# A change to a kernel

A Trainium2 kernel in raw Bass. Each change is traced through the code before it is run; then its result is given, and at the end why.

## The inputs

The reference program's inputs, by name, type and shape:

~~~text
x: float32 [2708, 256]
adj: float32 [2708, 2708]
L0_gnn_weight: float32 [256, 256]
L0_gnn_weight_u: float32 [4, 64, 1]
L0_gnn_weight_v: float32 [4, 64, 1]
L0_gnn_bias: float32 [1, 256]
L0_gnn_proj_w: float32 [256, 256]
L0_gnn_proj_b: float32 [256]
L0_ffn_gate_w: float32 [256, 16]
L0_ffn_gate_b: float32 [16]
L0_ffn_w1: float32 [16, 256, 512]
L0_ffn_b1: float32 [16, 512]
L0_ffn_w2: float32 [16, 512, 256]
L0_ffn_b2: float32 [16, 256]
L0_ffn_gamma: float32 [256]
L0_ffn_beta: float32 [256]
L1_gnn_Wqkv: float32 [256, 768]
L1_gnn_bqkv: float32 [768]
L1_gnn_Wout: float32 [256, 256]
L1_gnn_bout: float32 [256]
L1_gnn_graph_bias: float32 [1, 1, 1]
L1_ffn_ln_w: float32 [256]
L1_ffn_ln_b: float32 [256]
L1_ffn_W: float32 [256, 256]
L1_ffn_b: float32 [256]
~~~

## The kernel

This version passes the check below. Parts that the changes do not touch are left out, as marked.

~~~python
from contextlib import ExitStack
import concourse.bass as bass
from concourse import mybir
ALU = mybir.AluOpType
ACT = mybir.ActivationFunctionType
AX = mybir.AxisListType
F32 = mybir.dt.float32
F16 = mybir.dt.float16
BF16 = mybir.dt.bfloat16
U32 = mybir.dt.uint32
I32 = mybir.dt.int32
P = 128
N = 2708
D = 256
KD = D // P
NT = -(-N // P)
LAST = N - P
OVER = P * NT - N
H, HD = 4, 64
VW = HD + 1
NPAIR = NT // 2
BATCHES = [(a, min(a + 3, NPAIR)) for a in range(0, NPAIR, 3)]
GRP = 4
NG = -(-NT // GRP)
E, F, TOPK = 16, 512, 2
FB = F // P
XTILES = (TOPK * NT * P + E * (P - 1)) // P + 1
XTILES += XTILES % 2
# ... lines 29 to 34 stand in the diff
MASKED = -1e9
class Phase:
    def __init__(self, nc, name):
# ... lines 38 to 47 left out
    def sb(self, name, shape, dt=F32):
        return self.ctx.enter_context(self.nc.sbuf_tensor(f"{self.name}_{name}", shape, dt))
    def ps(self, name, shape, dt=F32):
        return self.ctx.enter_context(self.nc.psum_tensor(f"{self.name}_{name}", shape, dt))
# ... lines 52 to 54 left out
    def sems(self, names):
        return [self.sem(n) for n in names.split()]
# ... lines 57 to 83 left out
def first_adj(sp, io, adj, adj_in):
    for b in range(2):
        sp.dma_start(adj[:, b, :], io["adj"][b * P:(b + 1) * P, :]).then_inc(adj_in[b], 16)
def slot_pairs(eng, body):
    with eng.Fori(0, NPAIR - 1) as i:
# ... lines 89 to 92 left out
def slot_moments(dve, x, st, mom, stats, folded, moments, arrived=None):
    for k, (a, end) in enumerate(BATCHES):
        if arrived:
            dve.wait_ge(*arrived[k])
        with dve.Fori(2 * a, 2 * end) as t:
            dve.bn_stats(st[:, bass.ds(t, 1), :], x[:, bass.ds(t, 1), :]).then_inc(stats, 1)
        dve.wait_ge(stats, 2 * end)
        row_moments(dve, st, mom, 2 * a, 2 * end, folded, 3 * k).then_inc(moments, 1)
def slot_deviation(pool, t, mom, rs, neg_half, moments, chain, inv):
    for k, (a, end) in enumerate(BATCHES):
        if t == 2 * a:
            pool.wait_ge(moments, k + 1)
# ... lines 105 to 112 stand in the diff
        pwt = ph.sb("pwt", [P, KD, KD, P])
        uv = ph.sb("uv", [P, 2, D])
        prod = ph.sb("prod", [P, 2, KD, D])
# ... lines 116 to 126 stand in the diff
        xn = ph.sb("xn", [P, 2, D])
        xt = ph.sb("xt", [P, 2, KD, P])
        pt = ph.ps("pt", [P, 2, 512])
        pf = ph.ps("pf", [P, 2, 512])
        pv = ph.ps("pv", [P, 2, 512])
# ... lines 132 to 140 stand in the diff
        block = ph.block()
        @block.sync
        def _(sp):
# ... lines 144 to 146 left out
            for k, (a, end) in enumerate(BATCHES):
                s0, s1 = 2 * a, min(2 * end, NT - 1)
                sp.dma_start(X[:, s0:s1, :], io["x"][P * s0:P * s1, :].rearrange("(t p) d -> p t d", p=P)
                             ).then_inc(x_in[k], 16)
            sp.dma_start(X[:, NT - 1, :], io["x"][LAST:N, :]).then_inc(x_in[-1], 16)
            sp.dma_start(pw[:, :, :], io["L0_gnn_proj_w"].rearrange("(k p) o -> p k o", p=P)).then_inc(w_in, 16)
            sp.dma_start(bias[:, 0, :], io["L0_gnn_bias"].to_broadcast([P, D])).then_inc(w_in, 16)
            sp.dma_start(bias[:, 1, :], bcast_rows(io["L0_gnn_proj_b"], P)).then_inc(w_in, 16)
            first_adj(sp, io, keep["ADJ0"], keep["adj_in"])
            sp.wait_ge(cleared, 2)
            sp.dma_start(keep["XD"].rearrange("(j p) d -> p j d", p=P),
                         zeros[:, :].rearrange("p (a d) -> p a d", a=1).to_broadcast([P, XTILES, D])
                         ).then_inc(xd_zero, 16)
            sp.wait_ge(xd_zero, 16)
        @block.gpsimd
        def _(pool):
            pool.memset(ident[:, :], 0.0).then_inc(cleared, 1)
# ... lines 164 to 170 stand in the diff
            pool.affine_select(out=rows_kept[:, :], in_=rows_kept[:, :], compare_op=ALU.is_ge, fill=0.0,
                               base=-OVER, pattern=[[0, 1]], channel_multiplier=1).then_inc(consts, 1)
            pool.wait_ge(w_in, 48)
            pool.tensor_tensor(bias[:, 2, :], bias[:, 0, :], bias[:, 1, :], ALU.add).then_inc(bsum, 1)
            pool.wait_ge(bsum, 1)
            def normal(i, b):
                t = i * 2 + b
                slot_deviation(pool, t, mom, rs, neg_half, moments, pchain, inv)
                if some(i):
                    pool.wait_ge(turned[b], i)
                xs = X[:, bass.ds(t, 1), :]
                standard_rows(pool, xn[:, b:b + 1, :], xs, rs, t).then_inc(xn_done[b], 1)
                pool.wait_ge(xn_done[b], i + 1)
# ... lines 184 to 200 stand in the diff
            dve.memset(V[:, :, :, HD:VW], 1.0)
            dve.wait_ge(uv_in, 48)
            for j in range(2):
                for k in range(KD):
                    dve.tensor_tensor(prod[:, j, k, :], w[:, k, 0:D], uv[:, j, :], ALU.mult).then_inc(prods, 1)
            dve.wait_ge(prods, 5)
            for j in range(2):
                dve.tensor_reduce(wuv[:, j, :, :], prod[:, j, :, :].rearrange("p k (h o) -> p k h o", h=H),
                                  AX.X, ALU.add).then_inc(prods, 1)
            dve.wait_ge(prods, 7)
            for j in range(2):
# ... lines 212 to 222 stand in the diff
                t = i * 2 + b
                dve.wait_ge(v_mm[b], i + 1)
                dve.tensor_copy(V[:, bass.ds(t, 1), :, 0:HD],
                                pv[:, b:b + 1, 0:D].rearrange("p a (h o) -> p a h o", h=H)).then_inc(v_out[b], 1)
                dve.tensor_copy(F12[:, bass.ds(t, 1), :], pv[:, b:b + 1, D:D + 2 * H]).then_inc(v_out[b], 1)
                dve.wait_ge(p_mm[b], i + 1)
                dve.wait_ge(biased[b], i + 1)
                xs = X[:, bass.ds(t, 1), :]
                dve.tensor_tensor(xs, pp[:, b:b + 1, 0:D], xs, ALU.add).then_inc(x_out[b], 1)
            slot_pairs(dve, results)
            for b in range(2):
                dve.wait_ge(v_out[b], 2 * NPAIR)
# ... lines 235 to 249 stand in the diff
            pe.wait_ge(w_in, 48)
            pe.wait_ge(consts, 1)
            for k in range(KD):
                for j in range(KD):
                    mm = pe.transpose(pf[:, 0, (k * KD + j) * P:(k * KD + j + 1) * P],
                                      pw[:, j, k * P:(k + 1) * P], ident[:, :])
# ... lines 256 to 258 left out
            def turn(i, b):
# ... lines 260 to 262 left out
                for k in range(KD):
                    mm = pe.transpose(pt[:, b, k * P:(k + 1) * P], xn[:, b, k * P:(k + 1) * P], ident[:, :])
                mm.then_inc(turned[b], 1)
            def product(i, b):
# ... lines 267 to 275 left out
                for k in range(KD):
                    mm = pe.matmul(pp[:, b, 0:D], xt[:, b, k, :], pwt[:, k, :, :],
                                   start=(k == 0), stop=(k == KD - 1))
                mm.then_inc(p_mm[b], 1)
            turn(0, 0)
            def pair(i):
                turn(i, 1)
                product(i, 0)
                turn(i + 1, 0)
                product(i, 1)
            pair(0)
            with pe.Fori(1, NPAIR - 1) as i:
                pair(i)
            turn(NPAIR - 1, 1)
            product(NPAIR - 1, 0)
            product(NPAIR - 1, 1)
            pe.wait_ge(sel_done, 1)
            pe.wait_ge(split, 5)
            for b in range(2):
# ... lines 295 to 308 stand in the diff
            act.copy(pwt[:, :, :, :], pf[:, 0, :]).then_inc(pwt_sb, 1)
            act.wait_ge(pwt_sb, 1)
            def turned_out(i, b):
                act.wait_ge(turned[b], i + 1)
                act.copy(xt[:, b, :, :], pt[:, b, 0:D]).then_inc(xt_done[b], 1)
            turned_out(0, 0)
            with act.Fori(0, NPAIR - 1) as i:
# ... lines 316 to 322 stand in the diff
    i = i + n // (2 * H)
# ... lines 324 to 338 stand in the diff
TB = 3
# ... lines 340 to 351 stand in the diff
        rec = ph.sb("rec", [P, 2, H])
        ot = ph.sb("ot", [P, P])
# ... lines 354 to 369 stand in the diff
        def chunk(unit, c):
            i, b, h = unit
            k = (b * H + h) * NC + c
            return k % 2, i * (H * NC) + (k // 2 + 1)
        def uses(unit, g):
            i, b, h = unit
            return i * (2 * H * NG // TB) + ((b * H + h) * (NG // TB) + g // TB + 1)
        def pairs(unit):
# ... lines 378 to 384 stand in the diff
            i, b, h = unit
# ... lines 386 to 393 stand in the diff
            with sp.Fori(1, NPAIR - 1) as i:
                for b in range(2):
                    sp.wait_ge(masked[H - 1], i * 2 + (b - 1))
                    sp.dma_start(adj[:, b, :], io["adj"][bass.ds((i * 2 + b) * P, P), :]).then_inc(adj_in[b], 16)
            for b in range(2):
                sp.wait_ge(masked[H - 1], (NPAIR - 1) * 2 + b - 1)
                row = (NT - 2) * P if b == 0 else LAST
                sp.dma_start(adj[:, b, :], io["adj"][row:row + P, :]).then_inc(adj_in[b], 16)
        @block.gpsimd
        def _(pool):
            def tile(i, b):
                pool.wait_ge(adj_in[b], i * 16 + 16)
# ... lines 406 to 412 stand in the diff
                    pool.wait_ge(off_done[b], i * parts + (k + 1))
                    pool.nop(nofuse=True)
                    pool.tensor_tensor(adj[:, b, cols], adj[:, b, cols], off[:, b, cols],
                                       ALU.subtract).then_inc(adj_done[b], 1)
            with pool.Fori(0, NPAIR) as i:
                for b in range(2):
# ... lines 419 to 478 stand in the diff
                    dve.wait_ge(adj_done[b], i * parts + parts)
                for c in range(NC):
# ... lines 481 to 499 stand in the diff
                dve.wait_ge(back, pairs(unit))
                dve.wait_ge(rec_done, pairs(unit))
                for s in range(2):
                    cols = slice((h0 + s) * HD, (h0 + s + 1) * HD)
                    xs = X[:, bass.ds(i * 2 + b, 1), cols]
                    op = dve.scalar_tensor_tensor(xs, po[:, P + s * HD:P + (s + 1) * HD].rearrange(
# ... lines 506 to 532 stand in the diff
                i, b, h = unit
                c0, cn = CHUNKS[c]
# ... lines 535 to 547 stand in the diff
                i, b, h = unit
                pe.wait_ge(exp_done[h], tiles(unit))
                for g in groups:
                    if some(uses(unit, g) - 1):
                        pe.wait_ge(copied[BANKS[g]], uses(unit, g) - 1)
                    j0, end = group(g)
# ... lines 554 to 568 stand in the diff
                        mm = pe.matmul(po[s * HD:(s + 1) * HD, 0:P], V[:, j, h0 + s, 0:HD], wt[:, h0 // 2, s, j, :],
                                       start=(j == 0), stop=(j == NT - 1))
                if half == 1:
                    mm.then_inc(heads_in, 1)
            def turn_back(unit):
                pe.wait_ge(ot_done, pairs(unit))
                pe.transpose(po[:, P:2 * P], ot[:, :], ident[:, :]).then_inc(back, 1)
# ... lines 576 to 601 stand in the diff
    with Phase(nc, "p1") as ph:
        wqkv = ph.sb("wqkv", [P, KD, 3 * D])
# ... lines 604 to 606 left out
        rows_kept = ph.sb("rows_kept", [P, 1])
# ... lines 608 to 613 left out
        pt = ph.ps("pt", [P, 2, 512])
# ... lines 615 to 617 left out
        (w_in, b_in, scaled, kept0, kept, stats, moments, inv, pchain, folded, doubled, masked) = ph.sems(
            "w_in b_in scaled kept0 kept stats moments inv pchain folded doubled masked")
        xn_done, turned, xt_done, q_mm, k_mm, v_mm, q_full, k_full, high_done, low_done, v_out = (
# ... lines 621 to 648 left out
        def _(dve):
# ... lines 650 to 652 left out
            def results(i, b):
                t = i * 2 + b
                last = isinstance(i, int) and t == NT - 1
                col = LAST if last else t * P
# ... lines 657 to 681 left out
        def _(act):
# ... lines 683 to 694 left out
            def full_out(i, b):
                if some(i * 2):
                    act.wait_ge(low_done[b], i * 2)
                for j, (done, mm, src, scale) in enumerate(((q_full, q_mm, pq, HD ** -0.5),
                                                            (k_full, k_mm, pk, 1.0))):
                    act.wait_ge(mm[b], i + 1)
                    for h in range(H):
                        act.activation(full[:, b, j, h, :], src[:, b, h * P:(h + 1) * P], ACT.Identity,
                                       scale=scale, bias=bqk[:, j, h:h + 1]).then_inc(done[b], 1)
            turned_out(0, 0)
            def pair(i):
                turned_out(i, 1)
                full_out(i, 0)
                turned_out(i + 1, 0)
                full_out(i, 1)
# ... lines 710 to 716 left out
        def _(pe):
            pe.wait_ge(w_in, 16)
            pe.wait_ge(doubled, 8)
            def turn(i, b):
# ... lines 721 to 744 left out
            def pair(i):
                turn(i, 1)
                product(i, 0)
                turn(i + 1, 0)
                product(i, 1)
# ... lines 750 to 755 left out
def chunk_groups(c):
    first, end = c * CT, min(c * CT + CT, NT)
# ... lines 758 to 762 left out
            order += [("turn", hp, 0, c, g) for g in range(len(chunk_groups(c)))]
            if hp == 0 and c == 1:
                order.append(("project",))
            order += [("turn", hp, 1, c, g) for g in range(len(chunk_groups(c)))]
# ... lines 767 to 780 left out
    unit = later((i, b, 2 * hp), -2)
    return unit and (unit[0], unit[1], unit[2] // 2)
def layer1_attention(nc, io, keep, layer1):
    X, V, ident = keep["X"], keep["V"], keep["ident"]
    QT, KH, KL, adj, adj_in = (layer1[n] for n in ("QT", "KH", "KL", "ADJ1", "adj_in"))
    with Phase(nc, "a1") as ph:
        off = ph.sb("off", [P, N])
# ... lines 788 to 790 left out
        mx = ph.sb("mx", [P, H, NC + 1])
        den = ph.sb("den", [P, H, NC])
        tot = ph.sb("tot", [P, 2, H])
        spread = ph.sb("spread", [P, 2, HD])
# ... lines 795 to 801 left out
        off_done, scaled_adj, bias_done, qk_done, biased = (
            ph.sems(f"{n}0 {n}1") for n in "off_done scaled_adj bias_done qk_done biased".split())
        neg_max, exp_done = (ph.sems(" ".join(f"{n}{h}" for h in range(H))) for n in ("neg_max", "exp_done"))
        masked = [ph.sems(" ".join(f"masked{h}{c}" for c in range(NC))) for h in range(H)]
        turned, copied = (ph.sems(" ".join(f"{n}{k}" for k in range(TB))) for n in ("turned", "copied"))
        summed, rec_done, spread_done, heads_in, heads_out, gb_in, w_in = ph.sems(
# ... lines 808 to 811 left out
        def pairs(i, b, hp):
            return i * (2 * HPAIR) + (b * HPAIR + hp + 1)
        def bank(group):
            return GROUPS[group] % TB
        def uses(i, b, group, back=0):
            return i * (2 * ROUNDS) + (b * ROUNDS + GROUPS[group] // TB + 1 - back)
# ... lines 818 to 838 left out
        def _(pool):
            def bias(i, b):
# ... lines 841 to 858 left out
        def _(act):
            def exp_part(unit, c):
                i, b, h = unit
                c0, cn = CHUNKS[c]
                if c == 0:
                    act.wait_ge(neg_max[h], tiles(i, b))
                act.activation(sc[:, h, c0:c0 + cn], sc[:, h, c0:c0 + cn], ACT.Exp, bias=mx[:, h, NC:NC + 1],
                               accum_out=den[:, h, c:c + 1]).then_inc(exp_done[h], 1)
            def pair(i, b, hp):
                ahead = [(unit, c) for k in (2, 3) if (unit := later((i, b, 2 * hp), k)) for c in range(NC)]
                for c in range(NC):
                    for s in range(2):
                        copy_group(act, act.copy, i, b, ("turn", hp, s, c, 0))
                        if c == NC - 1 and s == 1:
                            shares = ("shares", hp)
                            act.wait_ge(turned[bank(shares)], uses(i, b, shares))
                            if pair_before(i, b, hp):
                                act.wait_ge(heads_out, pairs(*pair_before(i, b, hp)))
                            act.copy(share[:, :], tp[:, bank(shares), 0:P]).then_inc(copied[bank(shares)], 1)
                        if ahead:
                            exp_part(*ahead.pop(0))
# ... lines 880 to 884 left out
        def _(dve):
            def score(unit, c):
# ... lines 887 to 891 left out
                    read = ("turn", h // 2, h % 2, c, len(chunk_groups(c)) - 1)
                    dve.wait_ge(turned[bank(read)], uses(before[0], before[1], read))
                c0, cn = CHUNKS[c]
# ... lines 895 to 936 left out
            def pair(i, b, hp):
                unit = (i, b, 2 * hp)
                ahead = [(u, c) for k in (3, 4) if (u := later(unit, k)) for c in range(NC)]
                for c in range(NC):
                    for s in range(2):
                        copy_group(dve, dve.tensor_copy, i, b, ("turn", hp, s, c, 1))
                        if ahead:
                            score(*ahead.pop(0))
                    if c == 0 and pair_before(i, b, hp):
                        heads(*pair_before(i, b, hp))
                    if c == 1:
                        if hp == 0 and later(unit, -H):
                            project(*later(unit, -H)[:2], bank(("project",)))
                        elif hp == 0:
                            dve.wait_ge(turned[bank(("project",))], uses(i, b, ("project",)))
                            dve.tensor_copy(ot[:, 0, 0:1], tp[:, bank(("project",)), 0:1]
                                            ).then_inc(copied[bank(("project",))], 1)
                        reciprocals(i, b, hp)
                    if hp == 1 and later(unit, 2 * H):
                        t = later(unit, 2 * H)
                        if c == 0:
                            off_tile(*t[:2])
                        elif c == 1:
                            scale_tile(*t[:2])
# ... lines 961 to 1010 left out
            def weighted(i, b, hp, c):
                if c == 0 and pair_before(i, b, hp):
                    pe.wait_ge(heads_out, pairs(*pair_before(i, b, hp)))
                for g, (j0, end) in enumerate(chunk_groups(c)):
                    for s in range(2):
                        group = ("turn", hp, s, c, g)
                        pe.wait_ge(copied[bank(group)], uses(i, b, group))
                    for j in range(j0, end):
                        for s in range(2):
                            mm = pe.matmul(po[s * HD:(s + 1) * HD, 0:P], V[:, j, 2 * hp + s, 0:HD],
                                           wt[:, (hp * NC + c) % 2, s, j - c * CT, :],
                                           start=(j == 0), stop=(j == NT - 1))
                if c == NC - 1:
                    mm.then_inc(heads_in, 1)
# ... lines 1025 to 1030 left out
            def pair(i, b, hp):
                unit = (i, b, 2 * hp)
                ahead = [(u, c) for k in (3, 4) if (u := later(unit, k)) for c in range(NC)]
                for c in range(NC):
                    turn(i, b, hp, 0, c)
                    if ahead:
                        scores(*ahead.pop(0))
                    if c == 1 and hp == 0:
                        free_bank(i, b, ("project",))
                        if later(unit, -H):
                            project(*later(unit, -H)[:2], bank(("project",)))
                        else:
                            pe.transpose(tp[:, bank(("project",)), 0:P], ident[:, :], ident[:, :]
                                         ).then_inc(turned[bank(("project",))], 1)
                    turn(i, b, hp, 1, c)
                    if c == NC - 1:
                        shares(i, b, hp)
                    if ahead:
                        scores(*ahead.pop(0))
                    if c:
                        weighted(i, b, hp, c - 1)
                    elif pair_before(i, b, hp):
                        weighted(*pair_before(i, b, hp), NC - 1)
# ... lines 1054 to 1061 left out
def moe_route(nc, io, keep, moe):
    X, ident, neg_half = (keep[n] for n in ("X", "ident", "neg_half"))
    XF, POSI, GW, GD, TE = (moe[n] for n in ("XF", "POSI", "GW", "GD", "TE"))
# ... lines 1065 to 1069 left out
        before = ph.sb("before", [P, P])
# ... lines 1071 to 1077 left out
        lg = ph.sb("lg", [P, 2, NT, E])
# ... lines 1079 to 1091 left out
        pt = ph.ps("pt", [P, 2, 512])
# ... lines 1093 to 1099 left out
        turned, xt_done, g_mm, lg_done = (
            ph.sems(f"{n}0 {n}1") for n in "turned xt_done g_mm lg_done".split())
# ... lines 1102 to 1257 left out
    ident, TE, W1, W2, w_in = keep["ident"], moe["TE"], moe["W1"], moe["W2"], moe["w_in"]
# ... lines 1259 to 1263 left out
        rows = ph.sb("rows", [P, 2, D])
# ... lines 1265 to 1267 left out
        pt = ph.ps("pt", [P, 2, 512])
# ... lines 1269 to 1272 left out
        staged, rows_in, turned, xt_done, hid_mm, hid_done, y_mm, y_done, stored = (
            ph.sems(f"{n}0 {n}1") for n in
            "staged rows_in turned xt_done hid_mm hid_done y_mm y_done stored".split())
# ... lines 1276 to 1323 left out
            def pair(i):
                up(i, 1)
                turn(i + 1, 0)
                down(i, 0)
                up(i + 1, 0)
                turn(i + 1, 1)
                down(i, 1)
# ... lines 1331 to 1353 left out
            def pair(i):
                stage(i + 1, 0)
                y_out(i, 0)
                stage(i + 1, 1)
                y_out(i, 1)
# ... lines 1359 to 1383 left out
def moe_combine(nc, io, keep, moe):
    X, ident, neg_half = (keep[n] for n in ("X", "ident", "neg_half"))
    XF, POSI, GW, GD = (moe[n] for n in ("XF", "POSI", "GW", "GD"))
    NA = TOPK * NT
    with Phase(nc, "m2") as ph:
# ... lines 1389 to 1398 left out
        pt = ph.ps("pt", [P, 2, 512])
# ... lines 1400 to 1402 left out
        gt_ps, gt_sb, b_mm, first, second, third, z_done, zz_done, x_out = (
# ... lines 1404 to 1443 left out
        def _(act):
# ... lines 1445 to 1451 left out
            for t in range(NT):
# ... lines 1453 to 1455 left out
                act.activation(z[:, b, :], XF[:, t, :], ACT.Identity, scale=rs[:, 0, t:t + 1],
                               bias=rs[:, 1, t:t + 1]).then_inc(z_done[b], 1)
        @block.vector
        def _(dve):
            def weigh(i):
                rows = [XF[:, bass.ds(i * 2 + b, 1), :] for b in range(2)]
# ... lines 1462 to 1489 left out
RING = 4
LAG = 3
def layer1_ffn(nc, io, keep):
    X, ident, neg_half = (keep[n] for n in ("X", "ident", "neg_half"))
    with Phase(nc, "f1") as ph:
# ... lines 1495 to 1510 left out
        pt = ph.ps("pt", [P, RING, 512])
# ... lines 1512 to 1517 left out
        turned, yt_done, h_mm, tanh_done, g_done, silu_done, stat_done, y_done, res_done = (
# ... lines 1519 to 1544 left out
        def blend(dve, i, g):
            first = isinstance(i, int) and i == 0
# ... lines 1547 to 1657 left out
        def turn(pe, i, g):
# ... lines 1659 to 1690 left out
        def _(pe):
# ... lines 1692 to 1708 left out
            with pe.Fori(2, ITERS) as i:
# ... lines 1710 to 1713 left out
def build(nc, io):
    with ExitStack() as whole:
        def buffers(ctx, **shapes):
            return {n: ctx.enter_context(nc.sbuf_tensor(n, s[0], s[1] if len(s) > 1 else F32))
                    for n, s in shapes.items()}
        keep = buffers(whole, X=([P, NT, D],), ident=([P, P],), neg_half=([P, NT],))
        for name, rows in (("XD", XTILES * P), ("YD", XTILES * P)):
# ... lines 1721 to 1728 stand in the diff
        with ExitStack() as part:
            moe = buffers(part, XF=([P, NT, D],), POSI=([P, TOPK * NT], U32), GW=([P, TOPK, NT],),
                          GD=([P, NT, E],), TE=([1, XTILES], I32))
            with ExitStack() as weights:
                moe.update(buffers(weights, W1=([P, E, KD, F],), W2=([P, E, FB, D],)),
                           w_in=weights.enter_context(nc.semaphore("expert_weights_in")))
                moe_route(nc, io, keep, moe)
                moe_experts(nc, io, keep, moe)
            moe_combine(nc, io, keep, moe)
        with ExitStack() as part:
            layer1 = buffers(part, V1=([P, NT, H, VW],), QT=([P, H, NT * P], F16), KH=([P, H, N], F16),
                             KL=([P, H, N], F16), ADJ1=([P, 2, N],))
            layer1["adj_in"] = adj_in[2:]
            layer1_prepare(nc, io, {**keep, "V": layer1["V1"]}, layer1)
            layer1_attention(nc, io, {**keep, "V": layer1["V1"]}, layer1)
        layer1_ffn(nc, io, keep)
_INS = ["x", "adj", "L0_gnn_weight", "L0_gnn_weight_u", "L0_gnn_weight_v", "L0_gnn_bias", "L0_gnn_proj_w",
# ... lines 1746 to 1763 left out
~~~

## The check

Each version is built for the chip and then run in the instruction-level simulator with its race detector on. The run must end, and the outputs must be finite and agree with the reference within bounds. A version can fail by a data race, a semaphore race, a deadlock, NaN or inf, wrong values, a read of memory that it has not written, or a refusal by the build. The simulator fills memory that was never written with NaN and refuses most reads of bytes that still belong to an earlier tile.

## Change 1, to the kernel above

~~~diff
--- before.py
+++ after.py
@@ -29,6 +29,8 @@
 ITERS = 30
 EPS = 1e-5
 SLOPE = 0.2
+F1ROW = 32
+F2ROW = 64
 BIG = 3e38
 HUGE = 2.0 ** 63
 FLOOR = -1e37
@@ -105,8 +107,8 @@
             inverse_deviation(pool, mom, rs, neg_half, 2 * a, 2 * end, chain, 3 * k).then_inc(inv, 1)
             pool.wait_ge(inv, k + 1)
 def layer0_prepare(nc, io, keep):
-    X, V, F12, F2S, F1P, IDB, SEL, ident, neg_half = (
-        keep[n] for n in ("X", "V", "F12", "F2S", "F1P", "IDB", "SEL", "ident", "neg_half"))
+    X, V, F2S, FP, ROWS, SEL, HSEL, IDB, ident, neg_half = (
+        keep[n] for n in ("X", "V", "F2S", "FP", "ROWS", "SEL", "HSEL", "IDB", "ident", "neg_half"))
     with Phase(nc, "p0") as ph:
         w = ph.sb("w", [P, KD, D + 2 * H])
         pw = ph.sb("pw", [P, KD, D])
@@ -116,11 +118,12 @@
         wuv = ph.sb("wuv", [P, 2, KD, H])
         bias = ph.sb("bias", [P, 3, D])
         zeros = ph.sb("zeros", [P, D])
+        rows_kept = ph.sb("rows_kept", [P, 1])
         ones = ph.sb("ones", [P, P])
-        rows_kept = ph.sb("rows_kept", [P, 1])
         hsel = ph.sb("hsel", [P, H])
-        rest = ph.sb("rest", [P, 2, NT, H])
-        parts = ph.sb("parts", [P, NT, H, 3], BF16)
+        F12 = ph.sb("f12", [P, NT, 2 * H])
+        rest = ph.sb("rest", [P, 2, NT, 2 * H])
+        parts = ph.sb("parts", [P, NT, 2, F1ROW], BF16)
         st = ph.sb("st", [P, NT, 6])
         mom = ph.sb("mom", [P, 5, NT])
         rs = ph.sb("rs", [P, 4, NT])
@@ -132,9 +135,9 @@
         pp = ph.ps("pp", [P, 2, 512])
         x_in = ph.sems(" ".join(f"x_in{k}" for k in range(len(BATCHES))))
         (w_in, uv_in, cleared, consts, stats, moments, inv, pchain, folded, wuv_done, pwt_ps, pwt_sb,
-         bsum, xd_zero, prods, masked, split, f1_turned, f1_out, sel_done, f1_clear) = ph.sems(
+         bsum, xd_zero, prods, masked, split, parts_turned, f1_out, f2_out, sel_done, f1_clear) = ph.sems(
             "w_in uv_in cleared consts stats moments inv pchain folded wuv_done pwt_ps pwt_sb "
-            "bsum xd_zero prods masked split f1_turned f1_out sel_done f1_clear")
+            "bsum xd_zero prods masked split parts_turned f1_out f2_out sel_done f1_clear")
         xn_done, turned, xt_done, v_mm, p_mm, v_out, biased, x_out = (
             ph.sems(f"{n}0 {n}1") for n in
             "xn_done turned xt_done v_mm p_mm v_out biased x_out".split())
@@ -164,7 +167,10 @@
             pool.memset(zeros[:, :], 0.0).then_inc(cleared, 1)
             pool.memset(rows_kept[:, :], 1.0).then_inc(cleared, 1)
             pool.memset(neg_half[:, :], -0.5).then_inc(cleared, 1)
-            pool.memset(F1P[:, :], 0.0).then_inc(f1_clear, 1)
+            pool.memset(FP[:, :], 0.0).then_inc(f1_clear, 1)
+            pool.memset(parts[:, :, :, :], 0.0).then_inc(f1_clear, 1)
+            pool.wait_ge(f1_clear, 1)
+            pool.memset(FP[0:3 * H, :], 1.0).then_inc(f1_clear, 1)
             pool.wait_ge(cleared, 4)
             pool.affine_select(out=ident[:, :], in_=ident[:, :], compare_op=ALU.not_equal, fill=1.0, base=0,
                                pattern=[[-1, P]], channel_multiplier=1).then_inc(consts, 1)
@@ -184,17 +190,22 @@
                 pool.tensor_tensor(xs, xs, bias[:, 2:3, :], ALU.add).then_inc(biased[b], 1)
             for t in range(NT):
                 normal(t // 2, t % 2)
-        def f1_copies(eng, copy, first):
-            eng.wait_ge(f1_clear, 1)
-            for g in range(first, NG, 2):
-                t0, t1 = GRP * g, min(GRP * g + GRP, NT)
-                c0, c1 = t0 * P, min(t1 * P, N)
-                eng.wait_ge(f1_turned, g + 1)
-                copy(F1P[0:3 * H, c0:c1], turned_f1(t0, c0)[:, 0:c1 - c0]).then_inc(f1_out, 1)
-        def turned_f1(t0, col):
-            g = t0 // GRP
-            bank = (pf, pp, pt)[g // 2]
-            return bank[0:3 * H, g % 2, col - t0 * P:]
+        def turned_parts(g):
+            return (pf, pp, pt)[g // 2][:, g % 2, :]
+        def columns_out(eng, copy, g):
+            t0, t1 = GRP * g, min(GRP * g + GRP, NT)
+            eng.wait_ge(parts_turned, g + 1)
+            copy(FP[F2ROW:F2ROW + 3 * H, t0 * P:t1 * P], turned_parts(g)[0:3 * H, 0:(t1 - t0) * P]).then_inc(f2_out, 1)
+        def rows_out(eng, copy, g):
+            t0, t1 = GRP * g, min(GRP * g + GRP, NT - 1)
+            f1 = slice(F1ROW, F1ROW + 3 * H)
+            eng.wait_ge(f1_clear, 3)
+            eng.wait_ge(parts_turned, g + 1)
+            out = copy(FP[f1, t0 * P:t1 * P], turned_parts(g)[f1, 0:(t1 - t0) * P])
+            if t1 == NT - 1:
+                c = (t1 - t0) * P + OVER
+                out = copy(FP[f1, t1 * P:N], turned_parts(g)[f1, c:c + P - OVER])
+            out.then_inc(f1_out, 1)
         @block.vector
         def _(dve):
             dve.memset(ones[:, :], 1.0).then_inc(prods, 1)
@@ -212,11 +223,15 @@
                 dve.tensor_copy(w[:, :, D + j * H:D + (j + 1) * H], wuv[:, 1 - j, :, :]).then_inc(wuv_done, 1)
             dve.wait_ge(consts, 1)
             dve.tensor_copy(IDB[:, :], ident[:, :]).then_inc(sel_done, 1)
-            dve.tensor_reduce(hsel[:, :], ident[:, 0:3 * H].rearrange("p (h r) -> p h r", h=H), AX.X,
-                              ALU.add).then_inc(sel_done, 1)
-            dve.wait_ge(sel_done, 2)
+            for row, out in ((F2ROW, HSEL), (F1ROW, hsel)):
+                dve.tensor_reduce(out[:, :], ident[:, row:row + 3 * H].rearrange("p (h r) -> p h r", h=H), AX.X,
+                                  ALU.add).then_inc(sel_done, 1)
+            dve.wait_ge(sel_done, 3)
             for h in range(H):
                 dve.tensor_scalar(SEL[:, h, :], ones[:, :], hsel[:, h:h + 1], None, ALU.mult).then_inc(sel_done, 1)
+            dve.wait_ge(sel_done, 3 + H)
+            for b in range(2):
+                dve.tensor_copy(ROWS[:, b, :, :], SEL[:, :, :]).then_inc(sel_done, 1)
             slot_moments(dve, X, st, mom, stats, folded, moments,
                          [(s, 32 if s is x_in[-1] else 16) for s in x_in])
             def results(i, b):
@@ -235,15 +250,19 @@
             dve.wait_ge(consts, 2)
             dve.tensor_scalar(V[:, NT - 1, :, :], V[:, NT - 1, :, :], rows_kept[:, :], None, ALU.mult).then_inc(masked, 1)
             dve.tensor_scalar(F2S[:, :, :], F12[:, :, 0:H], SLOPE, None, ALU.mult).then_inc(masked, 1)
-            f1 = F12[:, :, H:2 * H]
+            f12 = F12[:, :, :]
+            dve.wait_ge(f1_clear, 3)
             for r in range(3):
-                dve.tensor_copy(parts[:, :, :, r], f1).then_inc(split, 1)
+                dve.tensor_copy(parts[:, :, :, r:3 * H:3], f12.rearrange("p t (s h) -> p t s h", s=2)).then_inc(split, 1)
                 dve.wait_ge(split, 2 * r + 1)
                 if r < 2:
-                    dve.tensor_tensor(rest[:, r, :, :], f1, parts[:, :, :, r], ALU.subtract).then_inc(split, 1)
+                    dve.tensor_tensor(rest[:, r, :, :].rearrange("p t (s h) -> p t s h", s=2),
+                                      f12.rearrange("p t (s h) -> p t s h", s=2), parts[:, :, :, r:3 * H:3],
+                                      ALU.subtract).then_inc(split, 1)
                     dve.wait_ge(split, 2 * r + 2)
-                    f1 = rest[:, r, :, :]
-            f1_copies(dve, dve.tensor_copy, 1)
+                    f12 = rest[:, r, :, :]
+            for g in (0, 2, 4, 5):
+                rows_out(dve, dve.tensor_copy, g)
             dve.wait_ge(masked, 2)
         @block.tensor
         def _(pe):
@@ -295,14 +314,11 @@
                 pe.wait_ge(x_out[b], NPAIR)
             for g in range(NG):
                 for t in range(GRP * g, min(GRP * g + GRP, NT)):
-                    col = min(t * P, LAST) - GRP * g * P
-                    if t < NT - 1:
-                        out, rows = turned_f1(GRP * g, GRP * g * P)[:, col:col + P], slice(0, P)
-                    else:
-                        out, rows = turned_f1(GRP * g, GRP * g * P)[:, col + OVER:col + P], slice(OVER, P)
-                    mm = pe.matmul(out, parts[:, t, :, :].rearrange("p h r -> p (h r)"), IDB[:, rows],
+                    col = (t - GRP * g) * P
+                    mm = pe.matmul(turned_parts(g)[0:F1ROW + 3 * H, col:col + P],
+                                   parts[:, t, :, :].rearrange("p s c -> p (s c)")[:, 0:F1ROW + 3 * H], IDB[:, :],
                                    start=True, stop=True)
-                mm.then_inc(f1_turned, 1)
+                mm.then_inc(parts_turned, 1)
         @block.scalar
         def _(act):
             act.wait_ge(pwt_ps, 1)
@@ -316,7 +332,10 @@
                 turned_out(i, 1)
                 turned_out(i + 1, 0)
             turned_out(NPAIR - 1, 1)
-            f1_copies(act, act.copy, 0)
+            for g in range(NG):
+                columns_out(act, act.copy, g)
+                if g in (1, 3):
+                    rows_out(act, act.copy, g)
 def later(unit, k):
     i, b, h = unit
     n = b * H + h + k
@@ -324,15 +343,25 @@
     if isinstance(i, int) and not 0 <= i < NPAIR:
         return None
     return i, n % (2 * H) // H, n % H
+class Unit(tuple):
+    def __new__(cls, i, b, h, turn):
+        unit = tuple.__new__(cls, (i, b, h))
+        unit.turn = turn % LB
+        return unit
+    def later(self, k):
+        moved = later(self, k)
+        return moved and Unit(*moved, self.turn + k)
 def over_units(eng, step):
-    def pair(i):
+    def pair(i, number):
         for b in range(2):
             for h in range(H):
-                step((i, b, h))
-    pair(0)
-    with eng.Fori(1, NPAIR - 1) as i:
-        pair(i)
-    pair(NPAIR - 1)
+                step(Unit(i, b, h, number * 2 * H + b * H + h))
+    pair(0, 0)
+    with eng.Fori(0, (NPAIR - 2) // LB) as m:
+        for r in range(LB):
+            pair(m * LB + (r + 1), r + 1)
+    pair(NPAIR - 1, NPAIR - 1)
+LB = 3
 CHUNKS = [(c, min(1024, N - c)) for c in range(0, N, 1024)]
 NC = len(CHUNKS)
 CT = 8
@@ -340,12 +369,12 @@
 HPAIR = H // 2
 BANKS = [g % TB for g in range(NG)]
 def layer0_attention(nc, io, keep):
-    X, V, F12, F2S, F1P, IDB, SEL, ident, adj, adj_in = (
-        keep[n] for n in ("X", "V", "F12", "F2S", "F1P", "IDB", "SEL", "ident", "ADJ0", "adj_in"))
+    X, V, F2S, FP, ROWS, SEL, HSEL, IDB, ident, adj, adj_in = (
+        keep[n] for n in ("X", "V", "F2S", "FP", "ROWS", "SEL", "HSEL", "IDB", "ident", "ADJ0", "adj_in"))
     with Phase(nc, "a0") as ph:
         off = ph.sb("off", [P, 2, N], BF16)
-        low = ph.sb("low", [P, 2, 1024])
-        lg = ph.sb("lg", [P, H, N])
+        f1s = ph.sb("f1s", [P, H, N])
+        lg = ph.sb("lg", [P, LB, N])
         wt = ph.sb("wt", [P, HPAIR, 2, NT, P])
         mx = ph.sb("mx", [P, H, 2])
         den = ph.sb("den", [P, H])
@@ -354,16 +383,18 @@
         fo = ph.ps("fo", [P, 2, 1024])
         tp = ph.ps("tp", [P, TB, 512])
         po = ph.ps("po", [P, 512])
-        off_done, adj_done, fo_done, low_done, leaky_done = (
-            ph.sems(f"{n}0 {n}1") for n in "off_done adj_done fo_done low_done leaky_done".split())
+        rows_done, off_done, adj_done, fo_done, leaky_done, spread, f1s_done = (
+            ph.sems(f"{n}0 {n}1") for n in "rows_done off_done adj_done fo_done leaky_done spread f1s_done".split())
         masked, neg_max, exp_done = (
             ph.sems(" ".join(f"{n}{h}" for h in range(H))) for n in "masked neg_max exp_done".split())
         turned, copied = (ph.sems(" ".join(f"{n}{k}" for k in range(TB))) for n in ("turned", "copied"))
         heads_in, ot_done, back, den_ok, rec_done, heads_out = ph.sems(
             "heads_in ot_done back den_ok rec_done heads_out")
         block = ph.block()
-        by_act = (0, 2, 3, 4)
         parts = 4
+        used = slice(0, F1ROW + 3 * H)
+        def last_unit(h):
+            return Unit(NPAIR - 1, 1, h, (NPAIR - 1) * 2 * H + H + h)
         def tiles(unit):
             i, b, h = unit
             return i * 2 + (b + 1)
@@ -378,7 +409,7 @@
             i, b, h = unit
             return i * (2 * HPAIR) + (b * HPAIR + h // 2 + 1)
         def first_of(unit):
-            return unit[0], unit[1], unit[2] // 2 * 2
+            return unit.later(-(unit[2] % 2))
         def group(g):
             return GRP * g, min(GRP * g + GRP, NT)
         def copies(eng, copy, unit, groups):
@@ -386,8 +417,8 @@
             for g in groups:
                 j, end = group(g)
                 eng.wait_ge(turned[BANKS[g]], uses(unit, g))
-                if later(first_of(unit), -4):
-                    eng.wait_ge(heads_in, pairs(later(first_of(unit), -4)))
+                if first_of(unit).later(-4):
+                    eng.wait_ge(heads_in, pairs(first_of(unit).later(-4)))
                 copy(wt[:, h // 2, h % 2, j:end, :], tp[:, BANKS[g], 0:(end - j) * P]).then_inc(copied[BANKS[g]], 1)
         @block.sync
         def _(sp):
@@ -406,7 +437,7 @@
                 pool.nop(nofuse=True)
                 for k in range(parts):
                     cols = slice(k * N // parts, (k + 1) * N // parts)
-                    pool.tensor_scalar(off[:, b, cols], adj[:, b, cols], 0.0, -HUGE, ALU.is_equal,
+                    pool.tensor_scalar(off[:, b, cols], adj[:, b, cols], 0.0, HUGE, ALU.is_equal,
                                        ALU.mult).then_inc(off_done[b], 1)
                 for k in range(parts):
                     cols = slice(k * N // parts, (k + 1) * N // parts)
@@ -419,60 +450,59 @@
                     tile(i, b)
         @block.scalar
         def _(act):
-            def low_part(unit, c):
-                i, b, h = unit
-                c0, cn = CHUNKS[c]
-                s, number = chunk(unit, c)
-                act.wait_ge(fo_done[s], number)
-                act.nop(nofuse=True)
-                act.activation(low[:, s, 0:cn], fo[:, s, 0:cn], ACT.Identity, scale=SLOPE,
-                               bias=F2S[:, bass.ds(i * 2 + b, 1), h]).then_inc(low_done[s], 1)
             def exp_part(unit):
                 h = unit[2]
                 act.wait_ge(neg_max[h], tiles(unit))
-                if later(first_of(unit), -H):
-                    act.wait_ge(den_ok, pairs(later(first_of(unit), -H)))
-                act.activation(lg[:, h, :], lg[:, h, :], ACT.Exp, bias=mx[:, h, 1:2],
+                if first_of(unit).later(-H):
+                    act.wait_ge(den_ok, pairs(first_of(unit).later(-H)))
+                act.activation(lg[:, unit.turn, :], lg[:, unit.turn, :], ACT.Exp, bias=mx[:, h, 1:2],
                                accum_out=den[:, h:h + 1]).then_inc(exp_done[h], 1)
             def sums_out(unit):
                 act.wait_ge(heads_in, pairs(unit))
-                if later(unit, -2):
-                    act.wait_ge(back, pairs(later(unit, -2)))
+                if unit.later(-2):
+                    act.wait_ge(back, pairs(unit.later(-2)))
                 act.copy(ot[:, :], po[:, 0:P]).then_inc(ot_done, 1)
+            def rows_of(unit):
+                i, b, h = unit
+                if unit.later(-H - 1):
+                    s, number = chunk(unit.later(-H - 1), NC - 1)
+                    act.wait_ge(fo_done[s], number)
+                act.nop(nofuse=True)
+                for k in range(H):
+                    act.activation(ROWS[0:3 * H, b, k, :], FP[F2ROW:F2ROW + 3 * H, bass.ds((i * 2 + b) * P, P)],
+                                   ACT.Identity, scale=HSEL[F2ROW:F2ROW + 3 * H, k:k + 1]).then_inc(rows_done[b], 1)
             def step(unit):
-                if later(unit, 2):
-                    low_part(later(unit, 2), 1)
-                if unit[2] % 2 == 0 and later(unit, -4):
-                    sums_out(later(unit, -4))
-                copies(act, act.copy, unit, by_act[0:2])
-                if later(unit, 2):
-                    low_part(later(unit, 2), 2)
-                if later(unit, 1):
-                    exp_part(later(unit, 1))
-                copies(act, act.copy, unit, by_act[2:])
-                if later(unit, 3):
-                    low_part(later(unit, 3), 0)
-            for h in range(2):
-                for c in range(NC):
-                    low_part((0, 0, h), c)
-            exp_part((0, 0, 0))
-            low_part((0, 0, 2), 0)
+                if unit[2] == 0 and unit.later(H):
+                    rows_of(unit.later(H))
+                copies(act, act.copy, unit, range(0, TB))
+                if unit[2] % 2 == 0 and unit.later(-4):
+                    sums_out(unit.later(-4))
+                if unit.later(1):
+                    exp_part(unit.later(1))
+                copies(act, act.copy, unit, range(TB, NG))
+            rows_of(Unit(0, 0, 0, 0))
+            for n in range(0, H * NC, 2):
+                act.wait_ge(spread[0], n // 2 + 1)
+                c0, cn = CHUNKS[n % NC]
+                act.activation(f1s[:, n // NC, c0:c0 + cn], fo[:, 0, 0:cn], ACT.Identity,
+                               scale=SLOPE).then_inc(f1s_done[0], 1)
+            exp_part(Unit(0, 0, 0, 0))
             over_units(act, step)
-            sums_out((NPAIR - 1, 1, 0))
-            sums_out((NPAIR - 1, 1, H - 2))
+            sums_out(last_unit(0))
+            sums_out(last_unit(H - 2))
         @block.vector
         def _(dve):
             def leaky(unit, c):
                 i, b, h = unit
                 c0, cn = CHUNKS[c]
                 s, number = chunk(unit, c)
-                if c == 0 and later(unit, -H):
+                if c == 0 and unit.later(-LB):
                     for g in range(NG - TB, NG):
-                        dve.wait_ge(turned[BANKS[g]], uses(later(unit, -H), g))
-                dve.wait_ge(low_done[s], number)
+                        dve.wait_ge(turned[BANKS[g]], uses(unit.later(-LB), g))
+                dve.wait_ge(fo_done[s], number)
                 dve.nop(nofuse=True)
-                dve.scalar_tensor_tensor(lg[:, h, c0:c0 + cn], fo[:, s, 0:cn], F12[:, bass.ds(i * 2 + b, 1), h],
-                                         low[:, s, 0:cn], ALU.add, ALU.max).then_inc(leaky_done[s], 1)
+                dve.scalar_tensor_tensor(lg[:, unit.turn, c0:c0 + cn], f1s[:, h, c0:c0 + cn], F2S[:, bass.ds(i * 2 + b, 1), h],
+                                         fo[:, s, 0:cn], ALU.add, ALU.max).then_inc(leaky_done[s], 1)
             def mask(unit):
                 i, b, h = unit
                 if h == 0:
@@ -481,19 +511,18 @@
                     s, number = chunk(unit, c)
                     dve.wait_ge(leaky_done[s], number)
                 dve.nop(nofuse=True)
-                dve.tensor_tensor_reduce(lg[:, h, :], lg[:, h, :], adj[:, b, :], 1.0, -BIG, ALU.mult, ALU.max,
+                dve.tensor_tensor_reduce(lg[:, unit.turn, :], lg[:, unit.turn, :], adj[:, b, :], 1.0, FLOOR, ALU.mult, ALU.max,
                                          mx[:, h, 0:1]).then_inc(masked[h], 1)
                 dve.wait_ge(masked[h], tiles(unit))
-                dve.tensor_scalar(mx[:, h, 1:2], mx[:, h, 0:1], FLOOR, -1.0, ALU.max,
-                                  ALU.mult).then_inc(neg_max[h], 1)
+                dve.tensor_scalar(mx[:, h, 1:2], mx[:, h, 0:1], -1.0, None, ALU.mult).then_inc(neg_max[h], 1)
             def reciprocals(unit):
                 two = slice(unit[2], unit[2] + 2)
                 for h in (unit[2], unit[2] + 1):
                     dve.wait_ge(exp_done[h], tiles(unit))
                 dve.tensor_scalar(rec[:, 0, two], den[:, two], 1e-30, None, ALU.max).then_inc(den_ok, 1)
                 dve.wait_ge(den_ok, pairs(unit))
-                if later(unit, -H):
-                    dve.wait_ge(heads_out, pairs(later(unit, -H)))
+                if unit.later(-H):
+                    dve.wait_ge(heads_out, pairs(unit.later(-H)))
                 dve.reciprocal(rec[:, 1, two], rec[:, 0, two]).then_inc(rec_done, 1)
             def finish(unit):
                 i, b, h0 = unit
@@ -506,27 +535,31 @@
                         "p (a o) -> p a o", a=1), rec[:, 1, h0 + s:h0 + s + 1], xs, ALU.mult, ALU.add)
                 op.then_inc(heads_out, 1)
             def step(unit):
-                ahead = later(unit, 2)
+                ahead = unit.later(2)
                 if ahead:
                     leaky(ahead, 0)
                     leaky(ahead, 1)
-                copies(dve, dve.tensor_copy, unit, (1,))
-                if ahead:
                     leaky(ahead, 2)
-                copies(dve, dve.tensor_copy, unit, (5,))
-                if unit[2] % 2 == 0 and later(unit, -4):
-                    finish(later(unit, -4))
+                if unit[2] % 2 == 0 and unit.later(-4):
+                    finish(unit.later(-4))
                 if ahead:
                     mask(ahead)
                 if unit[2] % 2:
                     reciprocals(first_of(unit))
+            for n in range(1, H * NC, 2):
+                dve.wait_ge(spread[1], n // 2 + 1)
+                c0, cn = CHUNKS[n % NC]
+                dve.tensor_scalar(f1s[:, n // NC, c0:c0 + cn], fo[:, 1, 0:cn], SLOPE, None,
+                                  ALU.mult).then_inc(f1s_done[1], 1)
+            for s in range(2):
+                dve.wait_ge(f1s_done[s], H * NC // 2)
             for h in range(2):
                 for c in range(NC):
-                    leaky((0, 0, h), c)
-                mask((0, 0, h))
+                    leaky(Unit(0, 0, h, h), c)
+                mask(Unit(0, 0, h, h))
             over_units(dve, step)
-            finish((NPAIR - 1, 1, 0))
-            finish((NPAIR - 1, 1, H - 2))
+            finish(last_unit(0))
+            finish(last_unit(H - 2))
         @block.tensor
         def _(pe):
             def logits(unit, c):
@@ -535,13 +568,14 @@
                 s, number = chunk(unit, c)
                 if h == 0 and c == 0:
                     pe.wait_ge(off_done[b], i * parts + parts)
+                    pe.wait_ge(rows_done[b], i * H + H)
                 if some(number - 1):
                     pe.wait_ge(leaky_done[s], number - 1)
                 spans = [(n0, min(512, cn - n0)) for n0 in range(0, cn, 512)]
                 for n0, nn in spans:
                     pe.matmul(fo[:, s, n0:n0 + nn], IDB[:, :], off[:, b, c0 + n0:c0 + n0 + nn], start=True, stop=False)
                 for n0, nn in spans:
-                    mm = pe.matmul(fo[:, s, n0:n0 + nn], SEL[:, h, :], F1P[:, c0 + n0:c0 + n0 + nn],
+                    mm = pe.matmul(fo[:, s, n0:n0 + nn], ROWS[used, b, h, :], FP[used, c0 + n0:c0 + n0 + nn],
                                    start=False, stop=True)
                 mm.then_inc(fo_done[s], 1)
             def turn(unit, groups):
@@ -554,15 +588,15 @@
                     for j in range(j0, end):
                         col = min(j * P, LAST)
                         mm = pe.transpose(tp[:, BANKS[g], (j - j0) * P:(j - j0 + 1) * P],
-                                          lg[:, h, col:col + P], ident[:, :])
+                                          lg[:, unit.turn, col:col + P], ident[:, :])
                     mm.then_inc(turned[BANKS[g]], 1)
             def weighted(unit, half):
                 i, b, h0 = unit
                 if half == 0:
-                    if later(unit, -2):
-                        pe.wait_ge(heads_out, pairs(later(unit, -2)))
+                    if unit.later(-2):
+                        pe.wait_ge(heads_out, pairs(unit.later(-2)))
                     for g in range(NG - TB, NG):
-                        pe.wait_ge(copied[BANKS[g]], uses((i, b, h0 + 1), g))
+                        pe.wait_ge(copied[BANKS[g]], uses(unit.later(1), g))
                 mid = NT // 2
                 for j in range(*((0, mid) if half == 0 else (mid, NT))):
                     for s in range(2):
@@ -576,26 +610,37 @@
             def step(unit):
                 even = unit[2] % 2 == 0
                 turn(unit, range(0, TB))
-                if later(unit, 2):
-                    logits(later(unit, 2), 2)
+                if unit.later(2):
+                    logits(unit.later(2), 2)
                 turn(unit, range(TB, NG))
-                if even and later(unit, -4):
-                    turn_back(later(unit, -4))
-                if later(unit, 3):
-                    logits(later(unit, 3), 0)
-                    logits(later(unit, 3), 1)
-                if later(first_of(unit), -2):
-                    weighted(later(first_of(unit), -2), 0 if even else 1)
+                if even and unit.later(-4):
+                    turn_back(unit.later(-4))
+                if unit.later(3):
+                    logits(unit.later(3), 0)
+                    logits(unit.later(3), 1)
+                if first_of(unit).later(-2):
+                    weighted(first_of(unit).later(-2), 0 if even else 1)
+            for n in range(H * NC):
+                if n >= 2:
+                    pe.wait_ge(f1s_done[n % 2], n // 2)
+                c0, cn = CHUNKS[n % NC]
+                for n0 in range(0, cn, 512):
+                    nn = min(512, cn - n0)
+                    mm = pe.matmul(fo[:, n % 2, n0:n0 + nn], SEL[used, n // NC, :], FP[used, c0 + n0:c0 + n0 + nn],
+                                   start=True, stop=True)
+                mm.then_inc(spread[n % 2], 1)
+            for s in range(2):
+                pe.wait_ge(f1s_done[s], H * NC // 2)
             for h in range(2):
                 for c in range(NC):
-                    logits((0, 0, h), c)
+                    logits(Unit(0, 0, h, h), c)
             for c in range(2):
-                logits((0, 0, 2), c)
+                logits(Unit(0, 0, 2, 2), c)
             over_units(pe, step)
-            turn_back((NPAIR - 1, 1, 0))
-            weighted((NPAIR - 1, 1, H - 2), 0)
-            weighted((NPAIR - 1, 1, H - 2), 1)
-            turn_back((NPAIR - 1, 1, H - 2))
+            turn_back(last_unit(0))
+            weighted(last_unit(H - 2), 0)
+            weighted(last_unit(H - 2), 1)
+            turn_back(last_unit(H - 2))
 def layer1_prepare(nc, io, keep, layer1):
     X, V, ident, neg_half = (keep[n] for n in ("X", "V", "ident", "neg_half"))
     QT, KH, KL = (layer1[n] for n in ("QT", "KH", "KL"))
@@ -1721,8 +1766,9 @@
             keep[name] = nc.dram_tensor(name, (rows, D), F32).ap()
         adj_in = [whole.enter_context(nc.semaphore(f"adj_in{k}")) for k in range(4)]
         with ExitStack() as part:
-            layer0 = buffers(part, V=([P, NT, H, VW],), F12=([P, NT, 2 * H],), F2S=([P, NT, H],),
-                             F1P=([P, N], BF16), IDB=([P, P], BF16), SEL=([P, H, P], BF16), ADJ0=([P, 2, N],))
+            layer0 = buffers(part, V=([P, NT, H, VW],), F2S=([P, NT, H],),
+                             FP=([P, NT * P], BF16), ROWS=([P, 2, H, P], BF16),
+                             HSEL=([P, H],), IDB=([P, P], BF16), SEL=([P, H, P], BF16), ADJ0=([P, 2, N],))
             layer0["adj_in"] = adj_in[:2]
             layer0_prepare(nc, io, {**keep, **layer0})
             layer0_attention(nc, io, {**keep, **layer0})
~~~

### Trace

1. The hunks in order.
- Constants `F1ROW = 32`, `F2ROW = 64`.
- p0: `F12` becomes local; `rest` is [P,2,22,8]; `parts` is [P,22,2,32] BF16; new semaphores `parts_turned`, `f2_out`.
- Pool: memsets of `FP`, `parts`, `FP[0:12]`, all on `f1_clear`.
- `turned_parts`, `columns_out`, `rows_out` replace `f1_copies`; they read banks of `pf`, `pp`, `pt`.
- DVE: `HSEL`, `hsel`, `SEL`, `ROWS` built on `sel_done`; the split covers both halves; `rows_out` for g = 0, 2, 4, 5.
- PE: matmuls write 44 partitions per tile.
- ACT: `columns_out` for every g, `rows_out` for g = 1, 3.
- `Unit.turn`, `LB = 3`, the loop unrolled by 3 pairs.
- a0: `low` removed, `f1s` [P,4,N] added, `lg` has 3 slots; semaphores `rows_done`, `spread`, `f1s_done`.
- `-HUGE` becomes `HUGE`; `rows_of`; `f1s` prologues on three engines; ACT takes all `copies`; `leaky`, `mask`, `logits` rewritten.
- `build`: `FP`, `ROWS`, `HSEL` added.

2. Numbers: NT = 22, NPAIR = 11, NG = 6, OVER = 108, LAST = 2580, NC = 3. `Fori(0, 3)` with r = 0..2 covers pairs 1..9. Eight units per pair and three pairs per trip give 24 units, a multiple of 3, so `turn` from `r + 1` equals the true unit number mod 3. Pair 10 starts at 80, which agrees with `last_unit`.

3. Pool memsets. `FP` is zeroed (+1), `parts` is zeroed (+1), then `pool.wait_ge(f1_clear, 1)` precedes `memset(FP[0:12], 1.0)`. Does value 1 mean the `FP` memset? Two increments are in flight without a wait between them. The Trainium skill ("GPSIMD Engine Reference") states that an instruction completes when all eight cores are done and that each core takes instructions in turn, so the first increment belongs to the `FP` memset. The later waits ask for 3, the full count. One engine feeds this semaphore, so little doubt remains here.

4. `FP[64:76]` against the zeroing. `columns_out` has no `f1_clear` wait. It waits on `parts_turned`; PE waits `split` ≥ 5; DVE runs `dve.wait_ge(f1_clear, 3)` before the first split copy. The chain orders ACT's write after all three memsets.

5. `sel_done`: IDB 1, two reduces 3, four `SEL` 7 (`3 + H`), two `ROWS` 9. PE's `wait_ge(sel_done, 1)` is met by the `IDB` copy, first on DVE's queue. `SEL` is non-zero on partitions 32..43, `HSEL` on 64..75. `ROWS[0:12]` is first zero and is overwritten by `rows_of` in the next phase.

6. Split and matmul. `parts[:, :, :, r:12:3]` is [P,22,2,4], matching `f12` as "p t s h". Columns 12..31 stay zero from the memset. The stationary operand takes columns 0:44: s = 0 (`F12[..., 0:4]`, f2) lands on output partitions 0..11, s = 1 (f1) on 32..43. Each matmul has `start=True, stop=True` and 128 columns, so nothing accumulates. Group 5 holds t = 20, 21 in columns 0:256.

7. Banks. `turned_parts(g)` is `pf[:,0]`, `pf[:,1]`, `pp[:,0]`, `pp[:,1]`, `pt[:,0]`, `pt[:,1]` for g = 0..5: one 512-column fp32 bank per group. PE writes bank g+1 while bank g is read, which is a different bank.

8. Readers of one bank. For g = 0, ACT runs `act.wait_ge(parts_turned, 1)` then copies `pf[0:12, 0, 0:512]`. DVE runs `rows_out(0)`: waits `f1_clear` ≥ 3 and `parts_turned` ≥ 1, then copies `pf[32:44, 0, 0:512]`. Does anything order the two? `f1_out` and `f2_out` are incremented, and no printed line waits on either. DVE's last earlier wait is `split` ≥ 5, so it stands ready at `parts_turned`; ACT has finished `turned_out` and stands at the same wait. One increment releases both onto the same bank. The same holds for g = 2, 4, 5. In the passing version `f1_copies` gave even groups to ACT and odd groups to DVE, so each bank had one reader; the change removes that separation. For g = 1, 3 both copies are on ACT.

9. Is that a conflict? The Trainium skill ("PSUM — Partial Sum Buffer") counts read against read as a collision on one bank and quadrant, and reports different quadrants of one bank as clean on the chip. ACT reads quadrant 0 (0..11), DVE quadrant 1 (32..43). The same page gives guarding by bank as the simple rule and tells readers to guard by bank. The granularity of the simulator's detector is not stated. What the code shows: two engines touch one bank at once, unordered, on every schedule, and only the quadrant split separates them.

10. `rows_out` extents. g = 4: t0 = 16, t1 = 20. g = 5: t1 = 21, first copy columns 2560:2688; c = 128 + 108 = 236, second copy 236:256, 20 columns into 2688:2708. Tile 21 holds rows 2580..2707, so local 108 is row 2688. Only the second copy increments; nothing in p0 reads `FP`. The phase-end lines, within lines 38 to 47, are left out.

11. `rows_of`. Input and `scale` start at partition 64, output at partition 0, 12 partitions. It overwrites `ROWS[0:12, b]` for unit u (h = 0) after `fo_done` of the last chunk of u−5, which is slot b two tiles back, h = 3. That matmul is the last reader of slot b. For u = 4 there is no u−5 and no earlier reader. PE waits `rows_done[b]` ≥ 4i+4. In ACT's step(u−4) the wait needs PE's `logits(u−5, 2)` from step(u−7), long issued. PE needs the rows in step(u−3), after ACT's step(u−4) begins; no cycle forms.

12. `f1s` prologue. n = 0..11 alternate `fo[:,0]` and `fo[:,1]` (two banks each); PE waits `f1s_done[n%2]` ≥ n//2; ACT reads slot 0, DVE slot 1. Each count ends at 6, the value PE and DVE wait for. ACT's six reads follow `rows_of(0)`, which waits on nothing from PE.

13. `lg` slots. `leaky(u, 0)` waits for PE's last three transpose groups of u−3, the previous owner of the slot. DVE's step(v) writes v+2 after `turn(v−1)`, which needs `exp_done` of v−1 and `copied` from ACT's step(v−1). PE's `logits(v+2, 0)` follows `turn(v−1)` and needs `leaky` of v+1, already issued. Removed `low_done` is replaced by `fo_done`, and `leaky_done` still frees `fo`. ACT's `copies` wait `heads_in` four units back, as before.

14. Values. `fo` = off + f1 + f2; `leaky` = max(0.2·f1 + 0.2·f2, fo). A non-edge gives `fo` ≈ 2^63 and `adj − off` = −2^63, product −2^126 ≈ −8.5e37: finite in fp32 and below `FLOOR`, which now seeds the max. Exp of about −8.5e37 is 0. One PSUM input only in `leaky`.

15. Space in a0, per partition: `f1s` 43328, `lg` 32496, `wt` 45056, `off` 10832, X 22528, V 22880, ADJ0 21664, FP 5632, ROWS 2048, SEL 1024, `ident`, `ot` 512 each, IDB 256, F2S 352, small tiles about 250: about 209,400 bytes against roughly 208 KiB = 212,992. It fits by about 3.5 KB.

16. Weighing. Counts, slots, values and space close. The one unordered pair is step 8: ACT and DVE on the same bank of `pf`, `pp`, `pt`, first at g = 0, in phase p0, before any attention code. It occurs on every schedule; it passes only if the detector tracks quadrants. The forecast is a PSUM bank conflict reported as a data race.

Verdict before the run: it fails with a data race (chance of passing: 42 in 100).

### Result

The version passed the check. It also gave the right result on a Trainium2 chip.

## Why change 1 passed

A near version failed with a data race:

~~~text
RaceCondition: Serialization hazard (Pool instruction with Q7 core 0 reading SBUF partitions 64-79 then Pool instruction with Q7 core 4 reading SBUF partitions 64-79): the earlier instruction is Pool instruction #79 and engine Pool is only synchronized with Pool instructions through #75 when the current instruction issues; two Q7 cores both reading, or both writing, the same 16 SBUF partitions at the same time can corrupt data and hang the Pool engine (seen on trn2 hardware). Make the Pool engine wait for the earlier instruction's completion before it issues the current one.
Earlier instruction:
[cut]
~~~

From that version to this one:

~~~diff
--- before.py
+++ after.py
@@ -436,7 +436,4 @@
                 pool.wait_ge(adj_in[b], i * 16 + 16)
                 pool.nop(nofuse=True)
-                for h in range(H):
-                    pool.tensor_scalar(ROWS[0:3 * H, b, h, :], FP[F2ROW:F2ROW + 3 * H, bass.ds((i * 2 + b) * P, P)],
-                                       HSEL[F2ROW:F2ROW + 3 * H, h:h + 1], None, ALU.mult).then_inc(rows_done[b], 1)
                 for k in range(parts):
                     cols = slice(k * N // parts, (k + 1) * N // parts)
@@ -466,5 +463,16 @@
                     act.wait_ge(back, pairs(unit.later(-2)))
                 act.copy(ot[:, :], po[:, 0:P]).then_inc(ot_done, 1)
+            def rows_of(unit):
+                i, b, h = unit
+                if unit.later(-H - 1):
+                    s, number = chunk(unit.later(-H - 1), NC - 1)
+                    act.wait_ge(fo_done[s], number)
+                act.nop(nofuse=True)
+                for k in range(H):
+                    act.activation(ROWS[0:3 * H, b, k, :], FP[F2ROW:F2ROW + 3 * H, bass.ds((i * 2 + b) * P, P)],
+                                   ACT.Identity, scale=HSEL[F2ROW:F2ROW + 3 * H, k:k + 1]).then_inc(rows_done[b], 1)
             def step(unit):
+                if unit[2] == 0 and unit.later(H):
+                    rows_of(unit.later(H))
                 copies(act, act.copy, unit, range(0, TB))
                 if unit[2] % 2 == 0 and unit.later(-4):
@@ -473,4 +481,5 @@
                     exp_part(unit.later(1))
                 copies(act, act.copy, unit, range(TB, NG))
+            rows_of(Unit(0, 0, 0, 0))
             for n in range(0, H * NC, 2):
                 act.wait_ge(spread[0], n // 2 + 1)
~~~

Two places could have broken.

The first is the PSUM banks from `turned_parts(g)`. For g = 0, 2, 4, 5, ACT reads `turned_parts(g)[0:3 * H, ...]` and DVE reads `turned_parts(g)[f1, ...]`, both released by `parts_turned`, with no wait between the two. `F1ROW = 32` keeps this right: partitions 0..11 and 32..43 lie in different quadrants. The Trainium skill ("PSUM — Partial Sum Buffer") says a collision needs the same bank and the same quadrant, and that different quadrants of one bank ran clean on trn2.

The second is building `ROWS[0:3 * H, b, ...]` from `FP[F2ROW:F2ROW + 3 * H, ...]`. The near version did this with `pool.tensor_scalar`. Q7 cores count from the operand's start partition, so core 0 read partitions 64-79. A following Pool instruction with start 0 gives those partitions to core 4. That was likely the first `off`/`adj` `tensor_scalar`, issued with no wait; the instruction text is cut. The message states the rule: two cores reading the same 16 partitions at once can corrupt data and hang Pool.

This version moves the work to ACT in `rows_of`, so Pool's `tile` keeps only start-0 operands. The wait on `fo_done[s]` for `unit.later(-H - 1)` holds the overwrite until PE's last read of that `ROWS` slot. The chip run gave the right result.

The trace in hindsight. Step 9 held the deciding fact: "ACT reads quadrant 0 (0..11), DVE quadrant 1 (32..43)". It also cited the page's report that different quadrants run clean, then kept the suspicion open on "The granularity of the simulator's detector is not stated". Step 16 turned that unknown into the forecast: "it passes only if the detector tracks quadrants". The assumption was that the page's simplified guard by bank is the hazard rule; the page's rule is bank × quadrant. `f1 = slice(F1ROW, F1ROW + 3 * H)` with `F1ROW = 32`, set against `[0:3 * H]`, closed step 8 before the run. The unordered pair does stand in the passing version and is harmless there.

Step 11 closed the `ROWS` overwrite correctly. Step 15's total omits `neg_half`, `HSEL`, `mx`, `den` and `rec` by name, but its "about 250" covers them, and the fit stands.

To carry over. When ACT and DVE read one PSUM bank with no order between them, compare their 32-partition quadrants: disjoint quadrants are not a collision. When a Pool instruction takes an operand that starts at a non-zero partition, check that a wait or an explicit drain separates it from the next Pool instruction in which another core touches those 16 partitions in the same way (both reading, or both writing).
